# A change to a kernel

A Trainium2 kernel in raw Bass. Each change is traced through the code before it is run; then its result is given, and at the end why.

## The inputs

From the reference program:

~~~python
kernel_name = 'mk_audio_tower_d1_tok_aud1d256_r4_f6013a'
~~~

The reference program's inputs, by name, type and shape:

~~~text
x: float32 [16, 4000]
L0_attn_Wq: float32 [64, 512]
L0_attn_Wk: float32 [64, 512]
L0_attn_Wv: float32 [64, 512]
L0_attn_Wo: float32 [512, 64]
L0_ffn_sW1: float32 [64, 64]
L0_ffn_sb1: float32 [64]
L0_ffn_sW2: float32 [64, 128]
L0_ffn_sb2: float32 [128]
L0_ffn_sW3: float32 [128, 64]
L0_ffn_sb3: float32 [64]
L0_ffn_eW1: float32 [4, 64, 128]
L0_ffn_eb1: float32 [4, 128]
L0_ffn_eW2: float32 [4, 128, 64]
L0_ffn_eb2: float32 [4, 64]
L0_ffn_eW3: float32 [4, 64, 64]
L0_ffn_eb3: float32 [4, 64]
L0_ffn_gW: float32 [64, 4]
L0_ffn_gb: float32 [4]
~~~

## The kernel

This version passes the check below. Parts that the changes do not touch are left out, as marked.

~~~python
from contextlib import ExitStack
import numpy as np
import concourse.bass as bass
from concourse import mybir
ALU = mybir.AluOpType
ACT = mybir.ActivationFunctionType
F32 = mybir.dt.float32
F16 = mybir.dt.float16
I32 = mybir.dt.int32
AX_X = mybir.AxisListType.X
NB, NS = 16, 4000
UP, WIN = 4, 64
HOP = WIN // UP
# ... lines 14 to 19 stand in the diff
NG = NB // 2
TB = 2 * P
TG = 2 * TB
# ... lines 23 to 29 stand in the diff
    at, out = 0, {}
    for name, n in sizes:
        out[name] = (at, at + n)
        at += n
    return out, at
CF, NCF = columns([("interp", 128), ("ident", 128), ("dft", 128), ("fold4", 128), ("minus_low", 1)])
CH, NCH = columns([("ident", 128), ("spread", 4 * 128)])
WA, NWA = columns([("q", H * F), ("k", H * F), ("v", H * F), ("o", H * F)])
WF, NWF = columns([("w1", E * 128 + F), ("gate", E), ("w2", E * F), ("w2s", 2 * 128), ("w3", 3 * F),
                   ("b1", E + 1), ("b2", 3), ("gb", E), ("b3", 2 * F)])
NV = 4 * E + 2
KV = 72
def constants():
    a = -0.75
    cf = np.zeros((128, NCF), np.float32)
    cf[:, slice(*CF["ident"])] = np.eye(128)
    for c in range(2):
        for i in range(HOP):
            for j in range(UP):
                for k in range(4):
                    t = abs(j / UP - (k - 1))
                    w = ((a + 2) * t - (a + 3)) * t * t + 1 if t <= 1 else ((a * t - 5 * a) * t + 8 * a) * t - 4 * a
                    cf[c * HOP + i + k, CF["interp"][0] + c * WIN + UP * i + j] += w
    n = np.arange(WIN)
# ... lines 54 to 62 stand in the diff
            cf[k, at + k] += 1
            cf[R, at + k] -= 2 if k else 1
            if k:
                cf[F - k, at + k] += 1
    for c in range(2):
        for v in range(2, 4):
            cf[c * NV + v * E:c * NV + v * E + E, CF["minus_low"][0]] = -1
        cf[c * NV + 4 * E + 1, CF["minus_low"][0]] = -1
    ch = np.zeros((128, NCH), np.float16)
    ch[:, slice(*CH["ident"])] = np.eye(128)
    for pair in range(2):
        for c in range(2):
            for v in range(2):
                for e in range(2):
                    at = CH["spread"][0] + (2 * pair + c) * 128 + e * F
                    ch[c * NV + v * E + 2 * pair + e, at:at + F] = 1
    return cf, ch
def build(nc, x, cf_in, ch_in, wa_in, wf_in, out, y_dram):
    with ExitStack() as ctx:
        def sb(name, shape, dt=F32):
            return ctx.enter_context(nc.sbuf_tensor(name, shape, dt))
        def sem(name):
            return ctx.enter_context(nc.semaphore(name))
        cf = sb("cf", [128, NCF])
        ch = sb("ch", [128, NCH], F16)
        wa = sb("wa", [F, NWA])
        wf = sb("wf", [128, NWF])
        area = sb("area", [128, 3 * NB * P + 2 * NB * F])
        tapsT = area[:, 0:NB * P]
        poly = area[:, NB * P:2 * NB * P]
        gauss = area[:, 2 * NB * P:3 * NB * P]
# ... lines 94 to 112 stand in the diff
        outW = sb("outW", [128, 2, F])
        XT = sb("XT", [128, 3, TG], F16)
        YP = sb("YP", [128, 2, 2, 2, TG], F16)
        YS = sb("YS", [128, 3, H, TG], F16)
        probs = sb("probs", [P, 3, 4, TB])
        ZS = sb("ZS", [128, 2, 2, TG])
        AO = sb("AO", [128, TB])
        h2 = sb("h2", [P, NB * 2, F])
# ... lines 121 to 133 left out
        w16 = sb("w16", [P, NB, KV], F16)
        WT = sb("WT", [KV, NB, P], F16)
# ... lines 136 to 138 left out
        ps = ctx.enter_context(nc.psum_tensor("ps", [128, 8, 512], F32))
        def half_bank(n, rows, tiles):
            return ps[0:rows, n, :].bitcast(F16)[:, 0:tiles * 128].rearrange("p (t n) -> p t n", t=tiles)
        ident = cf[:, slice(*CF["ident"])]
# ... lines 143 to 156 stand in the diff
        xt_mm, xt_cp, y_mm, y_hi, y_lo = (sem(s) for s in ("xt_mm", "xt_cp", "y_mm", "y_hi", "y_lo"))
        y_out = [[sem(f"y_out{i}_{k}") for k in range(2)] for i in range(2)]
        y_in = [[sem(f"y_in{i}_{k}") for k in range(2)] for i in range(3)]
        yd_mm, yd_hi, yd_lo = (sem(s) for s in ("yd_mm", "yd_hi", "yd_lo"))
        s_mm, s_act, z_mm, z_cp = (sem(s) for s in ("s_mm", "s_act", "z_mm", "z_cp"))
        ao_mm, ao_cp, ta_mm, h2_done = (sem(s) for s in ("ao_mm", "ao_cp", "ta_mm", "h2_done"))
        mirrored, packed = sem("mirrored"), sem("packed")
        ln_dve, ln_pool, x2s_done, x2t_mm, x2t_cp = (sem(s) for s in ("ln_dve", "ln_pool", "x2s_done", "x2t_mm", "x2t_cp"))
        w1_split, gate_mm, gate_dve, gate_act, b3_hi = (
            sem(s) for s in ("w1_split", "gate_mm", "gate_dve", "gate_act", "b3_hi"))
        route_done, wt_mm, wt_cp = (sem(s) for s in ("route_done", "wt_mm", "wt_cp"))
        l1_mm, l1_act, l1_dve, l2_mm, l2_act = (sem(s) for s in ("l1_mm", "l1_act", "l1_dve", "l2_mm", "l2_act"))
        wb_mm, mix_done, l3_mm, fo_cp, to_mm, res_done = (
            sem(s) for s in ("wb_mm", "mix_done", "l3_mm", "fo_cp", "to_mm", "res_done"))
# ... lines 171 to 186 stand in the diff
                    stage_read(sp, g - 3, k)
                sp.wait_ge(y_lo, 2 * g + k - 1)
                sp.dma_start(y_dram[g % 3][:, :, k, :], YP[:, g % 2, :, k, :]).then_inc(y_out[g % 2][k], 16)
            def read_back(g, k):
                sp.wait_ge(y_out[g % 2][k], 16 * ((g + 1) // 2))
                if g >= 3:
                    sp.wait_ge(s_mm, 8 * (g - 3) + 4 * (k + 1))
                stage = y_dram[g % 3]
                for hl in range(2):
                    for copy in range(2):
                        row = 64 * hl + R * copy
                        src = bass.AP(stage.tensor, stage.offset + (2 * hl + k) * TG,
                                      [[4 * TG, R], [R * 4 * TG, 4], [1, TG]])
                        sp.dma_start(YS[row:row + R, g % 3, 4 * k:4 * k + 4, :], src).then_inc(y_in[g % 3][k], 16)
# ... lines 201 to 205 left out
            for g in range(NG):
                sp.wait_ge(res_done, g + 1)
                sp.dma_start(out[2 * g:2 * g + 2, 0:NW - 1, :].rearrange("b (p c) f -> p b (c f)", c=2),
                             res[0:P - 1, g % 2].rearrange("p b c f -> p b (c f)")).then_inc(out_done[g % 2], 16)
                sp.dma_start(out[2 * g:2 * g + 2, NW - 1, :].rearrange("(a b) f -> a b f", a=1),
                             res[P - 1:P, g % 2, :, 0, :]).then_inc(out_done[g % 2], 16)
            for k in range(2):
                sp.wait_ge(out_done[k], 32 * (NG // 2))
        @block.tensor
        def _(pe):
            mm = nc.tensor.matmul
            def keep_warm(count):
                for _ in range(count):
# ... lines 219 to 236 stand in the diff
                           start=True, stop=True)
# ... lines 238 to 262 stand in the diff
                    pe.wait_ge(const16_in, 16)
                else:
                    pe.wait_ge(xs_pool, g)
                if g >= 1:
                    pe.wait_ge(xt_cp, g)
                if g >= 4:
# ... lines 269 to 275 stand in the diff
                                                ident16[0:P, 0:P])
                t.then_inc(xt_mm, 1)
            def y_project(g, k):
# ... lines 279 to 285 stand in the diff
                    last = mm(ps[R * i:R * i + R, 6, 0:TG], scoreP[:, k, i, :], XT[:, g % 3, :],
                              start=True, stop=True)
                last.then_inc(y_mm, 1)
# ... lines 289 to 299 stand in the diff
                g, t = divmod(n, 8)
                (bb, half), cj = unit_of[t // 2], t % 2
# ... lines 302 to 305 left out
                for j in range(2):
                    if g == 0:
                        pe.wait_ge(yd_lo, 4 * half + 2 * j + 2)
                    for c in range(4):
                        k0, k1 = R * c, min(R * c + R, P)
                        last = mm(ps[k0:k1, 2 * (n % 2) + j, 0:TG].rearrange("p (h n) -> p h n", h=2),
# ... lines 312 to 314 left out
                last.then_inc(s_mm, 1)
            def mix(n):
# ... lines 317 to 319 left out
                keys = P - cj
                pe.wait_ge(s_act, n + 1)
# ... lines 322 to 328 stand in the diff
                              start=(cj == 0), stop=(cj == 1))
                last.then_inc(z_mm, 1)
            def attn_out(g):
                pe.wait_ge(z_cp, 4 * g + 4)
                for half in range(2):
                    for c in range(2):
                        for o in range(2):
                            at = F * c + R * o
                            z = ZS[:, g % 2, half, :].rearrange("p (b c n) -> p b c n", b=2, c=2)[:, :, c, :]
                            last = mm(ps[at:at + R, 7, 0:TB].rearrange("p (b n) -> p b n", b=2),
                                      outW[:, half, R * o:R * o + R], z, start=(half == 0), stop=(half == 1))
                last.then_inc(ao_mm, 1)
            def attn_out_T(g):
                pe.wait_ge(ao_cp, g + 1)
                for bb in range(2):
                    for c in range(4):
                        q0, q1 = R * c, min(R * c + R, P)
                        last = mm(ps[q0:q1, 7, bb * 128:(bb + 1) * 128], AO[:, bb * P + q0:bb * P + q1], ident,
                                  start=True, stop=True)
                last.then_inc(ta_mm, 1)
            def x2_transpose(g):
# ... lines 350 to 353 left out
                xt = half_bank(7, 128, 4)
                for i in range(4):
                    for c in range(4):
                        last = nc.tensor.transpose(xt[R * c:R * c + R, i, 0:P], x2s[:, g % 2, i, R * c:R * c + R],
                                                   ident16[0:P, 0:P])
                last.then_inc(x2t_mm, 1)
            def gates(r):
                bank = 6 + r
# ... lines 362 to 365 left out
                for i in range(NB):
                    row = NB * r + i
                    last = mm(ps[0:P, bank, 2 * i * E:2 * (i + 1) * E],
                              X2T[:, row // 4, (row % 4) * P:(row % 4 + 1) * P],
                              wg[:].rearrange("p k e -> p (k e)"), start=True, stop=True)
                last.then_inc(gate_mm, 1)
            def routing_T(r):
                pe.wait_ge(route_done, r + 1)
                pe.wait_ge(w16_set, 1)
                wt = half_bank(6 + r, KV, 8)
                for b in range(8):
# ... lines 377 to 397 stand in the diff
                    y_project(2, n - 7)
                if t == (3 if g == 1 else 0) and 1 <= g < NG - 2:
                    x_transpose(g + 2)
                if t == (4 if g == 1 else 1) and 1 <= g < NG - 2:
                    y_project(g + 2, 0)
                if t == (5 if g == 1 else 3) and 1 <= g < NG - 2:
                    y_project(g + 2, 1)
                if t == (4 if g == 1 else 2) and g >= 1:
                    if g + 2 < NG:
                        pe.wait_ge(xt_cp, g + 3)
# ... lines 408 to 418 left out
            def layer1(g, e):
# ... lines 420 to 426 left out
                for k, w in enumerate((w1h, w1l)):
                    for c in range(2):
                        if e < E:
                            last = mm(ps[F * c:F * c + F, n % 3, 0:TG], w[:, e * 128 + F * c:e * 128 + F * c + F],
                                      X2T[:, g, :], start=(k == 0), stop=(k == 1))
                        else:
                            last = mm(ps[F * c:F * c + F, n % 3, 0:TB].rearrange("p (b n) -> p b n", b=2),
# ... lines 434 to 437 left out
            def layer2(g, k):
# ... lines 439 to 441 left out
                if k < 2:
# ... lines 443 to 445 left out
                    for j in range(2):
                        e = 2 * k + j
                        last = mm(ps[F * j:F * j + F, 3 + n % 2, 0:TG],
                                  wf[:, WF["w2"][0] + e * F:WF["w2"][0] + (e + 1) * F], H1[:, g % 2, e, :],
                                  start=True, stop=True)
                else:
                    pe.wait_ge(l1_dve, 2 * g + 2)
                    for c in range(2):
                        for m in range(2):
                            at = WF["w2s"][0] + c * 128 + F * m
                            o = ps[F * m:F * m + F, 3 + n % 2, 0:TG].rearrange("p (b c n) -> p b c n", b=2, c=2)
                            last = mm(o[:, :, c, :], wf[:, at:at + F],
# ... lines 458 to 460 left out
            def spread(g, k):
# ... lines 462 to 466 left out
                for c in range(2):
                    for e in range(2):
                        at = CH["spread"][0] + (2 * k + c) * 128 + F * e
                        o = ps[F * e:F * e + F, 5, 0:TG].rearrange("p (b c n) -> p b c n", b=2, c=2)[:, :, c, :]
                        last = mm(o, ch[0:KV, at:at + F], WT[:, 2 * g:2 * g + 2, :], start=True, stop=True)
# ... lines 472 to 487 left out
            def result_T(g):
                pe.wait_ge(fo_cp, g + 1)
                for bb in range(2):
                    for c in range(2):
                        q0, q1 = F * c, min(F * c + F, P)
                        last = mm(ps[q0:q1, OUT_BANK[g], bb * 128:(bb + 1) * 128],
# ... lines 494 to 547 left out
        dve1_at = {}
        gate_at = {}
        class Steps:
            def __init__(self, eng, s):
                self.eng, self.s, self.n = eng, s, 0
            def done(self, ins):
                ins.then_inc(self.s, 1)
                self.n += 1
                return self.n
            def wait(self, n=None):
                self.eng.wait_ge(self.s, self.n if n is None else n)
        @block.vector
# ... lines 560 to 612 stand in the diff
                st.wait(st.done(v.tensor_reduce(norm[:, 0, rows], of[:, rows, 0:NBIN], AX_X, ALU.add)))
                st.done(v.scalar_tensor_tensor(norm[:, 2, rows], norm[:, 0, rows], 2.0, norm[:, 1, rows],
                                               ALU.mult, ALU.subtract))
# ... lines 616 to 660 stand in the diff
                if g >= 3:
                    dve.wait_ge(y_out[g % 2][k], 16 * ((g - 1) // 2))
                if g >= 2:
                    v.tensor_copy(YP[:, g % 2, 0, k, :], ps[:, 6, 0:TG]).then_inc(y_hi, 1)
                dve.wait_ge(y_hi, m + 1)
                v.tensor_tensor(YP[:, g % 2, 1, k, :], ps[:, 6, 0:TG], YP[:, g % 2, 0, k, :],
                                ALU.subtract).then_inc(y_lo, 1)
# ... lines 668 to 679 left out
            def add_attention(g):
# ... lines 681 to 683 left out
                v.scalar_tensor_tensor(h2[:, rows, :], ps[0:P, 7, 0:4 * F].rearrange("p (t f) -> p t f", f=F), 0.0,
                                       tok[:, rows, :], ALU.max, ALU.add).then_inc(h2_done, 1)
# ... lines 686 to 741 left out
            def gate_gap(r):
                gst.wait()
# ... lines 744 to 749 left out
            def gate_rows(r):
# ... lines 751 to 759 left out
                gst.done(v.tensor_tensor(wv[:, :, :, E:2 * E], weight, wv[:, :, :, 0:E], ALU.subtract))
                v.tensor_tensor(wv[:, :, :, 3 * E:4 * E], weight, wv[:, :, :, 0:E], ALU.subtract).then_inc(route_done, 1)
            def routing_take(r):
                dve.wait_ge(wt_mm, r + 1)
                v.tensor_copy(WT[:, 8 * r:8 * r + 8, :], half_bank(6 + r, KV, 8)[:, :, 0:P]).then_inc(wt_cp, 1)
            def head_low(h):
                dve.wait_ge(yd_hi, h + 1)
# ... lines 767 to 789 stand in the diff
            centre(later)
            z_take(0, 1)
            dve.wait_ge(square_done, 1)
            total(later, masked)
            variance(later)
            z_take(0, 2)
            x_take(2)
            y_take(2, 0)
# ... lines 798 to 905 left out
                if g == 3:
                    routing_take(1)
# ... lines 908 to 980 stand in the diff
                fn(gt[:, 2], gt[:, 0], ACT.Sigmoid, scale=-1.0).then_inc(gate_act, 1)
            def gap_sigmoids(r):
                act.wait_ge(gate_dve, gate_at["gap", r])
                fn(gs[:, 5], gs[:, 4], ACT.Sigmoid).then_inc(gate_act, 1)
                fn(gs[:, 6], gs[:, 4], ACT.Sigmoid, scale=-1.0).then_inc(gate_act, 1)
            for n in range(8 * NG):
                act.wait_ge(s_mm, n + 1)
                if n >= 3:
                    act.wait_ge(z_mm, n - 2)
# ... lines 990 to 1003 stand in the diff
                    gap_sigmoids(0)
            def relu1(g, e):
# ... lines 1006 to 1009 left out
                fn(H1[:, g % 2, e, :], ps[:, n % 3, 0:TG], ACT.Relu,
                   bias=wf[:, WF["b1"][0] + e:WF["b1"][0] + e + 1]).then_inc(l1_act, 1)
            def relu2(g, k):
# ... lines 1013 to 1016 left out
                dst = H2r[:, g % 2, k, :] if k < 2 else H2[:, g % 2, 2, :]
                fn(dst, ps[:, 3 + n % 2, 0:TG], ACT.Relu,
                   bias=wf[:, WF["b2"][0] + k:WF["b2"][0] + k + 1]).then_inc(l2_act, 1)
# ... lines 1020 to 1031 left out
        def _(pool):
            v = nc.gpsimd
            v.memset(warm[:], 0.0).then_inc(warm_set, 1)
# ... lines 1035 to 1051 stand in the diff
                v.tensor_tensor(norm[:, 4, rows], norm[:, 3, rows], half_neg[0:P, rows],
                                ALU.pow).then_inc(rstd_done, 1)
            def split_rows(g):
                rows = slice(4 * g, 4 * g + 4)
                pool.wait_ge(rstd_done, min(g + 1, 5))
                v.tensor_tensor(xn[:, rows, :], mag[:, rows, 0:R],
                                norm[:, 4, rows].unsqueeze(2).broadcast_to([P, 4, R]), ALU.mult).then_inc(xn_pool, 1)
                high, low, twice = parts(rows)
# ... lines 1060 to 1062 left out
                v.tensor_tensor(low, twice, high, ALU.subtract).then_inc(xs_pool, 1)
            def norm2(g):
                pool.wait_ge(ln_dve, 3 * g + 2)
                v.tensor_tensor(lnsq[:], ln[:], ln[:], ALU.mult).then_inc(ln_pool, 1)
                pool.wait_ge(ln_dve, 3 * g + 3)
                v.tensor_scalar(lnst[:, 3, :], lnst[:, 2, :], 1.0 / F, EPS, ALU.mult, ALU.add).then_inc(ln_pool, 1)
# ... lines 1069 to 1071 left out
                v.tensor_tensor(x2[:], ln[:], lnst[:, 4, :].unsqueeze(2).broadcast_to([P, 4, F]),
                                ALU.mult).then_inc(ln_pool, 1)
                pool.wait_ge(ln_pool, 5 * g + 4)
                if g >= 2:
                    pool.wait_ge(x2t_mm, g - 1)
                v.tensor_copy(x2s[:, g % 2, :, 0:F], x2[:]).then_inc(ln_pool, 1)
# ... lines 1078 to 1089 stand in the diff
            pool.wait_ge(w1_split, 1)
            v.tensor_tensor(w1l[:], wf[:, 0:E * 128 + F + E], w1h[:], ALU.subtract).then_inc(w1_split, 1)
            b3 = wf[0:KV, slice(*WF["b3"])]
            v.tensor_copy(b3h[:], b3).then_inc(b3_hi, 1)
            pool.wait_ge(b3_hi, 1)
            v.tensor_scalar(b3h[:], b3h[:], cf[0:KV, slice(*CF["minus_low"])], None, ALU.mult).then_inc(b3_hi, 1)
            pool.wait_ge(b3_hi, 2)
            v.tensor_tensor(b3s[:], b3h[:], b3, ALU.add).then_inc(w1_split, 1)
# ... lines 1098 to 1106 left out
            for rows in (slice(0, 12), later):
                pool.wait_ge(dve1, dve1_at["token", later.start if rows == later else third.start])
                v.tensor_copy(tok[:, rows, NBIN:F], tok[:, rows, NBIN - 2:0:-1]).then_inc(mirrored, 1)
# ... lines 1110 to 1114 left out
def stacked(*blocks):
    return np.concatenate([a for a, n in blocks for _ in range(n)], axis=0)
def kernel(**inputs):
    import concourse.bacc as bacc
    from concourse.bass_utils import run_bass_kernel_spmd
    a = {k: np.asarray(v) for k, v in inputs.items()}
# ... lines 1121 to 1127 stand in the diff
        wf[rows:rows + block.shape[0], c0:c0 + block.shape[1]] = block
    for half in range(2):
# ... lines 1130 to 1144 left out
    put("gb", 0, 0, np.broadcast_to(ffn["gb"][None, :], (128, E)))
    last_bias = stacked((ffn["eb3"], 4), (ffn["sb3"][None, :], 2))
    for c in range(2):
# ... lines 1148 to 1155 stand in the diff
    out = nc.dram_tensor("tower_out", (NB, NW, F), F32, kind="ExternalOutput").ap()
    y_stage = [nc.dram_tensor(f"y_stage{i}", (128, 2, 2, TG), F16, kind="Internal").ap() for i in range(3)]
    build(nc, *aps, out, y_stage)
    r = run_bass_kernel_spmd(nc, [arrays], core_ids=[0])
    return r.results[0]["tower_out"]
~~~

## The check

Each version is built for the chip and then run in the instruction-level simulator with its race detector on. The run must end, and the outputs must be finite and agree with the reference within bounds. A version can fail by a data race, a semaphore race, a deadlock, NaN or inf, wrong values, a read of memory that it has not written, or a refusal by the build. The simulator fills memory that was never written with NaN and refuses most reads of bytes that still belong to an earlier tile.

## Change 1, to the kernel above

~~~diff
--- before.py
+++ after.py
@@ -14,6 +14,7 @@
 NW = (UP * (NS - 1) + 1 - WIN) // WIN + 1
 P = (NW + 1) // 2
 TAP = 2 * HOP + 3
+TAPS = 36
 NBIN = WIN // 2 + 1
 F, H, E = WIN, 8, 4
 R = F // 2
@@ -23,7 +24,7 @@
 QSCALE = 64.0
 SCORE_SCALE = float(F) ** 0.5 / QSCALE
 ALPHA, BETA = 0.12, 0.9
-HEAD_BANK = (2, 3, 5, 6, 4, 7, 5, 4)
+HEAD_BANK = (2, 3, 4, 5, 7, 4, 5, 7)
 EPS = 1e-5
 OUT_BANK = (NG - 1) * (6,) + (7,)
 def columns(sizes):
@@ -54,9 +55,9 @@
     for c in range(2):
         at = CF["dft"][0] + c * WIN
         for k in range(NBIN):
-            cf[c * WIN + n, at + k] = np.cos(2 * np.pi * n * k / WIN)
+            cf[c * WIN + n, at + k] = 0.5 * np.cos(2 * np.pi * n * k / WIN)
         for k in range(1, NBIN - 1):
-            cf[c * WIN + n, at + NBIN + k - 1] = np.sin(2 * np.pi * n * k / WIN)
+            cf[c * WIN + n, at + NBIN + k - 1] = 0.5 * np.sin(2 * np.pi * n * k / WIN)
     for r in range(4):
         at = CF["fold4"][0] + r * R
         for k in range(R):
@@ -94,19 +95,19 @@
         spec2 = area[0:P, 3 * NB * P:].rearrange("p (t f) -> p t f", f=F)
         H1 = area[:, 0:2 * (E + 1) * TG].rearrange("p (s e n) -> p s e n", s=2, e=E + 1)
         H2 = area[:, 2 * (E + 1) * TG:2 * (E + 4) * TG].rearrange("p (s k n) -> p s k n", s=2, k=3)
-        mag = sb("mag", [P, NB * 2, NBIN])
+        square7 = sb("square7", [128, NB * P])
+        mag = sb("mag", [P, NB * 2, NBIN + 1])
         masked = sb("masked", [P, NB * 2, NBIN])
         dist = sb("dist", [P, NB * 2, NBIN])
         tok = sb("tok", [P, NB * 2, F])
-        stat = sb("stat", [P, 2, NB * 2])
         norm = sb("norm", [P, 8, NB * 2])
         xn = sb("xn", [P, NB * 2, R])
         xs = sb("xs", [P, NB * 2, 4 * R], F16)
         half_neg = sb("half_neg", [128, 2 * NB])
         warm = sb("warm", [128, 128], F16)
         idle = sb("idle", [1, 1])
-        wqT = sb("wqT", [F, H, 128])
-        wkT = sb("wkT", [F, H, R])
+        wqT = sb("wqT", [128, H // 2, 128])
+        wkT = sb("wkT", [128, H // 2, R])
         wvT = sb("wvT", [F, H, R])
         scoreW = sb("scoreW", [128, H, 4, R], F16)
         scoreP = sb("scoreP", [128, 2, 4, R], F16)
@@ -143,14 +144,14 @@
         ident16 = ch[:, slice(*CH["ident"])]
         interp_in, const_in, const16_in, attn_w_in, ffn_w_in = (
             sem(s) for s in ("interp_in", "const_in", "const16_in", "attn_w_in", "ffn_w_in"))
-        taps_in = [sem(f"taps_in{q}") for q in range(4)]
+        taps_in = [sem(f"taps_in{q}") for q in range(2)]
         w16_set = sem("w16_set")
-        warm_set, idle_set, pad_set, interp_mm, gsq_done, gauss_done, poly_dve, poly_act, sum_pool, sum_dve = (
-            sem(s) for s in ("warm_set", "idle_set", "pad_set", "interp_mm", "gsq_done", "gauss_done", "poly_dve",
-                             "poly_act", "sum_pool", "sum_dve"))
-        level_pool, over_pool, masked_pool = (sem(s) for s in ("level_pool", "over_pool", "masked_pool"))
+        warm_set, idle_set, interp_mm, gsq_done, gauss_done, poly_done, sum_done = (
+            sem(s) for s in ("warm_set", "idle_set", "interp_mm", "gsq_done", "gauss_done", "poly_done", "sum_done"))
         dft_mm, sq_done, act1, dve1 = (sem(s) for s in ("dft_mm", "sq_done", "act1", "dve1"))
-        wfold_mm, wfold_cp, wprod_mm, wprod_cp = (sem(s) for s in ("wfold_mm", "wfold_cp", "wprod_mm", "wprod_cp"))
+        wfold_mm, vfold_mm, wq_cp, wk_cp, wv_cp, wprod_mm, wprod_hi, wprod_lo, wout_mm, wout_cp = (
+            sem(s) for s in ("wfold_mm", "vfold_mm", "wq_cp", "wk_cp", "wv_cp", "wprod_mm", "wprod_hi", "wprod_lo",
+                             "wout_mm", "wout_cp"))
         xn_pool = sem("xn_pool")
         xs0_done, xs_pool, half_set, square_done, rstd_done = (
             sem(s) for s in ("xs0_done", "xs_pool", "half_set", "square_done", "rstd_done"))
@@ -171,16 +172,14 @@
         out_done = [sem("out_done0"), sem("out_done1")]
         block = ctx.enter_context(nc.Block())
         first, others, third, later = slice(0, 8), slice(8, 2 * NB), slice(8, 12), slice(12, 2 * NB)
-        middle, last = slice(8, 20), slice(20, 2 * NB)
+        second, rest = slice(8, 16), slice(16, 2 * NB)
         unit_of = [(bb, half) for half in range(2) for bb in range(2)]
         def stage_read(eng, g, k):
             eng.wait_ge(y_in[g % 3][k], 64 * ((g - 1) // 3 + 1))
         @block.sync
         def _(sp):
-            for q in range(4):
-                cols = slice(4 * q * P, 4 * (q + 1) * P)
-                sp.wait_ge(pad_set, q + 1)
-                sp.dma_start(tapsT[0:TAP, cols], x[:, cols]).then_inc(taps_in[q], 16)
+            for i, cols in enumerate((slice(0, 4 * P), slice(4 * P, NB * P))):
+                sp.dma_start(tapsT[0:TAPS, cols], x[:, cols]).then_inc(taps_in[i], 16)
             sp.dma_start(wf[:], wf_in).then_inc(ffn_w_in, 16)
             def send(g, k):
                 if g >= 4:
@@ -219,18 +218,16 @@
                     mm(ps[:, 0, :].rearrange("p (a n) -> p a n", a=4), warm[:],
                        warm[:].unsqueeze(1).broadcast_to([128, 4, 128]), start=True, stop=True)
             pe.wait_ge(warm_set, 1)
-            keep_warm(8)
+            keep_warm(5)
             pe.wait_ge(interp_in, 16)
             for q in range(4):
-                pe.wait_ge(taps_in[q], 16)
-                mm(ps[:, 4 + q, 0:4 * P], cf[:, slice(*CF["interp"])], tapsT[:, 4 * q * P:4 * (q + 1) * P],
+                if q < 2:
+                    pe.wait_ge(taps_in[q], 16)
+                mm(ps[:, 4 + q, 0:4 * P], cf[0:TAPS, slice(*CF["interp"])], tapsT[0:TAPS, 4 * q * P:4 * (q + 1) * P],
                    start=True, stop=True).then_inc(interp_mm, 1)
             pe.wait_ge(const_in, 16)
             for q in range(4):
-                if q < 2:
-                    pe.wait_ge(sum_pool, q + 1)
-                else:
-                    pe.wait_ge(sum_dve, q - 1)
+                pe.wait_ge(sum_done, q + 1)
                 for i in range(4):
                     b = 4 * q + i
                     t = mm(ps[0:P, q, i * 128:(i + 1) * 128], poly[:, b * P:(b + 1) * P], cf[:, slice(*CF["dft"])],
@@ -238,25 +235,33 @@
                 t.then_inc(dft_mm, 1)
             pe.wait_ge(attn_w_in, 16)
             fold4 = cf[0:F, slice(*CF["fold4"])]
+            for p in range(H // 2):
+                mm(ps[:, 4, p * 128:(p + 1) * 128], wa[:, WA["q"][0] + p * 128:WA["q"][0] + (p + 1) * 128], fold4,
+                   start=True, stop=True)
+            for p in range(H // 2):
+                t = mm(ps[:, 5, p * R:(p + 1) * R], wa[:, WA["k"][0] + p * 128:WA["k"][0] + (p + 1) * 128],
+                       fold4[:, 0:R], start=True, stop=True)
+            t.then_inc(wfold_mm, 1)
+            pe.wait_ge(sq_done, 4)
             for h in range(H):
-                mm(ps[0:F, 4 + h // 4, (h % 4) * 128:(h % 4 + 1) * 128],
-                   wa[:, WA["q"][0] + h:WA["q"][1]:H], fold4, start=True, stop=True)
+                t = mm(ps[0:F, 3, h * R:(h + 1) * R], wa[:, WA["v"][0] + h * F:WA["v"][0] + (h + 1) * F],
+                       fold4[:, 0:R], start=True, stop=True)
+            t.then_inc(vfold_mm, 1)
+            pe.wait_ge(wq_cp, 1)
+            pe.wait_ge(wk_cp, 1)
             for h in range(H):
-                mm(ps[0:F, 6, h * R:(h + 1) * R], wa[:, WA["k"][0] + h:WA["k"][1]:H], fold4[:, 0:R],
-                   start=True, stop=True)
-            for h in range(H):
-                t = mm(ps[0:F, 7, h * R:(h + 1) * R], wa[:, WA["v"][0] + h:WA["v"][1]:H], fold4[:, 0:R],
+                k0 = F * (h % 2)
+                t = mm(ps[:, 6 + h % 2, (h // 2) * 128:(h // 2 + 1) * 128].rearrange("p (r f) -> p r f", r=4),
+                       wqT[k0:k0 + F, h // 2, :], wkT[k0:k0 + F, h // 2, :].unsqueeze(1).broadcast_to([F, 4, R]),
                        start=True, stop=True)
-            t.then_inc(wfold_mm, 1)
-            pe.wait_ge(wfold_cp, 3)
-            for h in range(H):
-                mm(ps[:, 4 + h // 4, (h % 4) * 128:(h % 4 + 1) * 128].rearrange("p (r f) -> p r f", r=4), wqT[:, h, :],
-                   wkT[:, h, :].unsqueeze(1).broadcast_to([F, 4, R]), start=True, stop=True)
+            t.then_inc(wprod_mm, 1)
+            pe.wait_ge(wv_cp, 1)
             for h in range(H):
                 at = R * (h % 4)
-                t = mm(ps[at:at + R, 6, (h // 4) * F:(h // 4 + 1) * F], wvT[:, h, :],
+                t = mm(ps[at:at + R, 2, (h // 4) * F:(h // 4 + 1) * F], wvT[:, h, :],
                        wa[:, WA["o"][0] + h * F:WA["o"][0] + (h + 1) * F], start=True, stop=True)
-            t.then_inc(wprod_mm, 1)
+            t.then_inc(wout_mm, 1)
+            keep_warm(8)
             def x_transpose(g):
                 if g == 0:
                     pe.wait_ge(xs0_done, 1)
@@ -269,7 +274,7 @@
                     pe.wait_ge(h2_done, g - 3)
                 if g >= 5:
                     pe.wait_ge(x2t_cp, g - 4)
-                xt = half_bank(7, 128, 4)
+                xt = half_bank(7 if g else 1, 128, 4)
                 for i in range(4):
                     for c in range(4):
                         t = nc.tensor.transpose(xt[R * c:R * c + R, i, 0:P], xs[:, 4 * g + i, R * c:R * c + R],
@@ -279,7 +284,6 @@
                 pe.wait_ge(xt_cp, g + 1)
                 if g == 1 and k == 0:
                     pe.wait_ge(packed, 1)
-                    pe.wait_ge(yd_lo, 4)
                 else:
                     pe.wait_ge(y_lo, 2 * g + k - 2)
                 for i in range(4):
@@ -289,11 +293,12 @@
             def y_direct(h):
                 if h == 0:
                     pe.wait_ge(xt_cp, 1)
-                    pe.wait_ge(wprod_cp, 4)
-                if h == 5:
+                    pe.wait_ge(wprod_lo, 2)
+                    pe.wait_ge(wout_cp, 1)
+                if h == 4:
                     pe.wait_ge(xt_cp, 2)
-                if h >= 6:
-                    pe.wait_ge(yd_lo, 3 if h == 6 else 5)
+                if h >= 5:
+                    pe.wait_ge(yd_lo, h - 2)
                 mm(ps[:, HEAD_BANK[h], 0:TG], scoreW[:, h].rearrange("p r f -> p (r f)"), XT[:, 0, :],
                    start=True, stop=True).then_inc(yd_mm, 1)
             def scores(n):
@@ -322,7 +327,9 @@
                 if cj == 0 and 4 * g + u >= 2:
                     pe.wait_ge(z_cp, 4 * g + u - 1)
                 if n == 0:
-                    pe.wait_ge(yd_lo, H)
+                    pe.wait_ge(yd_lo, 6)
+                if n == 2:
+                    pe.wait_ge(yd_lo, 7)
                 for hh in range(4):
                     last = mm(ps[R * hh:R * hh + R, 4 + bb, half * TB:(half + 1) * TB],
                               xn[0:keys, 4 * g + 2 * bb + cj, :], probs[0:keys, n % 3, hh, :],
@@ -377,21 +384,20 @@
                     last = nc.tensor.transpose(wt[:, b, 0:P], w16[:, 8 * r + b, :], ident16[0:P, 0:P])
                 last.then_inc(wt_mm, 1)
             x_transpose(0)
-            for h in range(5):
+            for h in range(4):
                 y_direct(h)
             x_transpose(1)
+            y_project(1, 0)
             for n in range(8 * NG):
                 g, t = divmod(n, 8)
                 scores(n)
                 if n >= 2:
                     mix(n - 2)
                 if n == 0:
-                    y_direct(5)
-                    y_project(1, 0)
-                    y_direct(6)
+                    for h in range(4, 7):
+                        y_direct(h)
+                    y_project(1, 1)
                     y_direct(7)
-                if n == 1:
-                    y_project(1, 1)
                 if n == 6:
                     x_transpose(2)
                 if n in (7, 8):
@@ -560,53 +566,54 @@
         def _(dve):
             v = nc.vector
             for q in range(4):
-                v.memset(tapsT[:, 4 * q * P:4 * (q + 1) * P], 0.0).then_inc(pad_set, 1)
-            r = 0.5 ** 0.5
-            for q in range(2):
                 cols = slice(4 * q * P, 4 * (q + 1) * P)
                 dve.wait_ge(gsq_done, q + 1)
-                v.tensor_scalar(poly[:, cols], ps[:, 4 + q, 0:4 * P], 1.3, r, ALU.add, ALU.mult).then_inc(poly_dve, 1)
-                dve.wait_ge(poly_dve, 2 * q + 1)
-                v.tensor_tensor(poly[:, cols], poly[:, cols], poly[:, cols], ALU.mult).then_inc(poly_dve, 1)
-            for q in (2, 3):
-                cols = slice(4 * q * P, 4 * (q + 1) * P)
-                dve.wait_ge(poly_act, q - 1)
+                v.scalar_tensor_tensor(poly[:, cols], ps[:, 4 + q, 0:4 * P], 4.0, square7[:, cols],
+                                       ALU.mult, ALU.add).then_inc(poly_done, 1)
+                dve.wait_ge(poly_done, q + 1)
                 dve.wait_ge(gauss_done, q + 1)
-                v.tensor_tensor(poly[:, cols], poly[:, cols], gauss[:, cols], ALU.add).then_inc(sum_dve, 1)
+                v.scalar_tensor_tensor(poly[:, cols], poly[:, cols], 1.2, gauss[:, cols],
+                                       ALU.add, ALU.add).then_inc(sum_done, 1)
             st = Steps(dve, dve1)
-            def wide(row, rows, n, of=stat):
+            def wide(row, rows, n, of):
                 return of[:, row, rows].unsqueeze(2).broadcast_to([P, rows.stop - rows.start, n])
-            for rows in (first, others):
-                dve.wait_ge(sq_done, 1 if rows == first else 4)
+            def peaks(rows):
+                return mag[:, rows, NBIN:NBIN + 1].broadcast_to([P, rows.stop - rows.start, NBIN])
+            def power(rows, q):
+                dve.wait_ge(sq_done, q)
                 dve1_at["power", rows.start] = st.done(
                     v.tensor_tensor(spec2[:, rows, 1:NBIN - 1], spec2[:, rows, 1:NBIN - 1],
                                     spec2[:, rows, NBIN:F], ALU.add))
-            for i, rows in enumerate((first, others)):
-                dve.wait_ge(act1, i + 1)
-                dve1_at["peak", rows.start] = st.done(
-                    v.tensor_reduce(stat[:, 0, rows], mag[:, rows, :], AX_X, ALU.max))
-                if rows == first:
-                    st.wait()
-                    dve1_at["over"] = st.done(
-                        v.scalar_tensor_tensor(masked[:, rows, :], wide(0, rows, NBIN), -ALPHA, mag[:, rows, :],
-                                               ALU.mult, ALU.add))
+            def over(rows):
+                dve1_at["over", rows.start] = st.done(
+                    v.scalar_tensor_tensor(masked[:, rows, :], peaks(rows), -ALPHA, mag[:, rows, 0:NBIN],
+                                           ALU.mult, ALU.add))
             def distance(rows):
+                st.wait(st.done(v.tensor_tensor(masked[:, rows, :], masked[:, rows, :], mag[:, rows, 0:NBIN], ALU.mult)))
                 dve1_at["dist", rows.start] = st.done(
-                    v.scalar_tensor_tensor(dist[:, rows, :], wide(0, rows, NBIN), -BETA, masked[:, rows, :],
+                    v.scalar_tensor_tensor(dist[:, rows, :], peaks(rows), -BETA, masked[:, rows, :],
                                            ALU.mult, ALU.add))
-            def clip(rows):
-                st.done(v.scalar_tensor_tensor(masked[:, rows, :], wide(0, rows, NBIN), BETA, masked[:, rows, :],
-                                               ALU.mult, ALU.min))
+            power(first, 1)
+            st.wait()
+            dve1_at["peak"] = st.done(
+                v.tensor_reduce(spec2[:, first, NBIN], spec2[:, first, 0:NBIN], AX_X, ALU.max))
+            power(second, 2)
+            power(rest, 4)
+            dve.wait_ge(act1, 1)
+            over(first)
+            dve.wait_ge(wfold_mm, 1)
+            v.tensor_copy(wqT[:].rearrange("p a n -> p (a n)"), ps[:, 4, :]).then_inc(wq_cp, 1)
+            dve.wait_ge(act1, 2)
+            st.wait(st.done(v.tensor_reduce(mag[:, others, NBIN], mag[:, others, 0:NBIN], AX_X, ALU.max)))
+            over(others)
             dve.wait_ge(act1, 3)
-            st.wait(st.done(v.tensor_tensor(masked[:, first, :], masked[:, first, :], mag[:, first, :], ALU.mult)))
             distance(first)
-            clip(first)
-            dve.wait_ge(wfold_mm, 1)
-            v.tensor_copy(wqT[:].rearrange("p (a h) n -> p a (h n)", a=2), ps[0:F, 4:6, :]).then_inc(wfold_cp, 1)
+            dve.wait_ge(act1, 4)
+            distance(others)
             def soft_minimum(rows):
                 st.wait()
                 dve1_at["token", rows.start] = st.done(
-                    v.tensor_tensor(tok[:, rows, 0:NBIN], masked[:, rows, :], dist[:, rows, :], ALU.add))
+                    v.tensor_tensor(tok[:, rows, 0:NBIN], masked[:, rows, :], dist[:, rows, :], ALU.subtract))
             def total(rows, of):
                 st.wait()
                 st.done(v.tensor_tensor(norm[:, 1, rows], of[:, rows, 0], of[:, rows, R], ALU.add))
@@ -616,45 +623,39 @@
             def centre(rows):
                 st.wait()
                 dve1_at["centred", rows.start] = st.done(
-                    v.scalar_tensor_tensor(mag[:, rows, :], wide(2, rows, NBIN, norm), -1.0 / F,
+                    v.scalar_tensor_tensor(mag[:, rows, 0:NBIN], wide(2, rows, NBIN, norm), -1.0 / F,
                                            tok[:, rows, 0:NBIN], ALU.mult, ALU.add))
             def square(rows):
                 st.wait()
-                st.done(v.tensor_tensor(masked[:, rows, :], mag[:, rows, :], mag[:, rows, :], ALU.mult))
+                st.done(v.tensor_tensor(masked[:, rows, :], mag[:, rows, 0:NBIN], mag[:, rows, 0:NBIN], ALU.mult))
             def variance(rows):
                 st.wait()
                 dve1_at["variance", rows.start] = st.done(
                     v.tensor_scalar(norm[:, 3, rows], norm[:, 2, rows], 1.0 / F, EPS, ALU.mult, ALU.add))
-            dve.wait_ge(act1, 6)
+            dve.wait_ge(act1, 5)
             soft_minimum(first)
             total(first, tok)
             centre(first)
             square(first)
             total(first, masked)
             variance(first)
-            dve.wait_ge(act1, 7)
-            n = st.done(v.tensor_tensor(masked[:, last, :], masked[:, last, :], mag[:, last, :], ALU.mult))
-            dve.wait_ge(masked_pool, 1)
-            st.wait(n)
-            distance(others)
+            dve.wait_ge(wprod_hi, 1)
+            for k in range(2):
+                low = scoreW[F:128].rearrange("p (i k) r f -> p k i (r f)", k=2)[:, k]
+                v.scalar_tensor_tensor(low, ps[F:128, 6 + k, :].rearrange("p (i n) -> p i n", i=4), QSCALE, low,
+                                       ALU.mult, ALU.subtract).then_inc(wprod_lo, 1)
             rows = slice(0, 4)
             dve.wait_ge(rstd_done, 1)
             st.wait(st.done(v.tensor_tensor(xn[:, rows, :], mag[:, rows, 0:R], wide(4, rows, R, norm), ALU.mult)))
             high, low, twice = parts(rows)
             st.wait(st.done(v.tensor_copy(high, twice)))
             v.tensor_tensor(low, twice, high, ALU.subtract).then_inc(xs0_done, 1)
-            dve.wait_ge(wprod_cp, 2)
-            for k in range(2):
-                v.scalar_tensor_tensor(scoreW[F:128, 4 * k:4 * k + 4].rearrange("p h r f -> p (h r f)"),
-                                       ps[F:128, 4 + k, :], QSCALE,
-                                       scoreW[F:128, 4 * k:4 * k + 4].rearrange("p h r f -> p (h r f)"),
-                                       ALU.mult, ALU.subtract).then_inc(wprod_cp, 1)
             def x_take(g):
                 dve.wait_ge(xt_mm, g + 1)
                 if g >= 3:
                     dve.wait_ge(s_mm, 8 * (g - 2))
                 v.tensor_copy(XT[:, g % 3, :].rearrange("p (t n) -> p t n", t=4),
-                              half_bank(7, 128, 4)[:, :, 0:P]).then_inc(xt_cp, 1)
+                              half_bank(7 if g else 1, 128, 4)[:, :, 0:P]).then_inc(xt_cp, 1)
             def y_take(g, k):
                 m = 2 * g + k - 2
                 dve.wait_ge(y_mm, m + 1)
@@ -767,23 +768,24 @@
                 v.tensor_tensor(YS[F:128, 0, h, :], ps[F:128, HEAD_BANK[h], 0:TG], YS[F:128, 0, h, :],
                                 ALU.subtract).then_inc(yd_lo, 1)
             x_take(0)
-            clip(others)
-            for h in range(4):
-                head_low(h)
+            head_low(0)
+            head_low(1)
             x_take(1)
-            dve.wait_ge(act1, 10)
+            head_low(2)
+            head_low(3)
+            y_take(1, 0)
+            head_low(4)
+            dve.wait_ge(act1, 6)
             soft_minimum(third)
-            head_low(4)
+            head_low(5)
             total(third, tok)
-            head_low(5)
+            head_low(6)
+            y_take(1, 1)
+            head_low(7)
             centre(third)
-            head_low(6)
-            y_take(1, 0)
             square(third)
-            head_low(7)
             total(third, masked)
             variance(third)
-            y_take(1, 1)
             soft_minimum(later)
             z_take(0, 0)
             total(later, tok)
@@ -908,73 +910,64 @@
         @block.scalar
         def _(act):
             n_interp = CF["interp"][1]
-            act.dma_start(cf[:, 0:n_interp], cf_in[:, 0:n_interp]).then_inc(interp_in, 16)
+            act.dma_start(cf[0:TAPS, 0:n_interp], cf_in[0:TAPS, 0:n_interp]).then_inc(interp_in, 16)
             act.dma_start(cf[:, n_interp:], cf_in[:, n_interp:]).then_inc(const_in, 16)
             act.dma_start(wa[:], wa_in).then_inc(attn_w_in, 16)
             act.dma_start(ch[:], ch_in).then_inc(const16_in, 16)
             fn = nc.scalar.activation
-            r = 0.5 ** 0.5
-            def gauss_square(q):
+            for q in range(4):
+                cols = slice(4 * q * P, 4 * (q + 1) * P)
                 act.wait_ge(interp_mm, q + 1)
-                fn(gauss[:, 4 * q * P:4 * (q + 1) * P], ps[:, 4 + q, 0:4 * P], ACT.Square, bias=-0.7).then_inc(gsq_done, 1)
-            def gauss_exp(q):
-                cols = slice(4 * q * P, 4 * (q + 1) * P)
+                fn(square7[:, cols], ps[:, 4 + q, 0:4 * P], ACT.Square, bias=-0.7).then_inc(gsq_done, 1)
                 act.wait_ge(gsq_done, q + 1)
-                fn(gauss[:, cols], gauss[:, cols], ACT.Exp, bias=float(np.log(0.5)), scale=-0.5).then_inc(gauss_done, 1)
-            def poly_square(q):
-                fn(poly[:, 4 * q * P:4 * (q + 1) * P], ps[:, 4 + q, 0:4 * P], ACT.Square,
-                   bias=1.3 * r, scale=r).then_inc(poly_act, 1)
-            gauss_square(0)
-            gauss_exp(0)
-            gauss_square(1)
-            gauss_square(2)
-            gauss_exp(1)
-            poly_square(2)
-            gauss_exp(2)
-            gauss_square(3)
-            poly_square(3)
-            gauss_exp(3)
-            act.wait_ge(idle_set, 1)
-            fn(idle[:], idle[:], ACT.Sqrt)
-            for q in range(4):
+                fn(gauss[:, cols], square7[:, cols], ACT.Exp, scale=-0.5).then_inc(gauss_done, 1)
+            def spectrum_square(q):
                 act.wait_ge(dft_mm, q + 1)
                 fn(spec2[:, 8 * q:8 * q + 8, :], ps[0:P, q, :].rearrange("p (t f) -> p t f", f=F),
                    ACT.Square).then_inc(sq_done, 1)
-            for rows in (first, others):
-                act.wait_ge(dve1, dve1_at["power", rows.start])
-                fn(mag[:, rows, :], spec2[:, rows, 0:NBIN], ACT.Sqrt).then_inc(act1, 1)
-            def distance_terms(rows, n):
+            spectrum_square(0)
+            spectrum_square(1)
+            act.wait_ge(idle_set, 1)
+            fn(idle[:], idle[:], ACT.Sqrt)
+            spectrum_square(2)
+            spectrum_square(3)
+            act.wait_ge(dve1, dve1_at["peak"])
+            fn(mag[:, first, :], spec2[:, first, 0:NBIN + 1], ACT.Sqrt).then_inc(act1, 1)
+            act.wait_ge(dve1, dve1_at["power", rest.start])
+            fn(mag[:, others, 0:NBIN], spec2[:, others, 0:NBIN], ACT.Sqrt).then_inc(act1, 1)
+            fn(idle[:], idle[:], ACT.Sigmoid)
+            def mask(rows):
+                act.wait_ge(dve1, dve1_at["over", rows.start])
+                fn(masked[:, rows, :], masked[:, rows, :], ACT.Sigmoid).then_inc(act1, 1)
+            def distance_plus(rows):
                 act.wait_ge(dve1, dve1_at["dist", rows.start])
-                fn(dist[:, rows, :], dist[:, rows, :], ACT.Abs).then_inc(act1, 1)
-                act.wait_ge(act1, n + 1)
-                fn(dist[:, rows, :], dist[:, rows, :], ACT.Sigmoid).then_inc(act1, 1)
-            def distance_log(rows, n):
-                act.wait_ge(act1, n + 2)
-                fn(dist[:, rows, :], dist[:, rows, :], ACT.Ln).then_inc(act1, 1)
-            act.wait_ge(dve1, dve1_at["over"])
-            fn(masked[:, first, :], masked[:, first, :], ACT.Sigmoid).then_inc(act1, 1)
+                fn(dist[:, rows, :], dist[:, rows, :], ACT.Softplus).then_inc(act1, 1)
+            mask(first)
             act.wait_ge(wfold_mm, 1)
-            for dst, bank in ((wkT, 6), (wvT, 7)):
-                fn(dst[:].rearrange("p h n -> p (h n)"), ps[0:F, bank, 0:H * R], ACT.Copy).then_inc(wfold_cp, 1)
-            distance_terms(first, 3)
-            distance_log(first, 3)
-            act.wait_ge(over_pool, 1)
-            fn(masked[:, others, :], masked[:, others, :], ACT.Sigmoid).then_inc(act1, 1)
+            fn(wkT[:].rearrange("p a n -> p (a n)"), ps[:, 5, 0:H // 2 * R], ACT.Copy).then_inc(wk_cp, 1)
+            mask(others)
+            fn(idle[:], idle[:], ACT.Softplus)
+            distance_plus(first)
+            distance_plus(others)
+            act.wait_ge(vfold_mm, 1)
+            fn(wvT[:].rearrange("p h n -> p (h n)"), ps[0:F, 3, 0:H * R], ACT.Copy).then_inc(wv_cp, 1)
             act.wait_ge(wprod_mm, 1)
-            fn(scoreW[:].rearrange("p (a h) r f -> p a (h r f)", a=2), ps[:, 4:6, :], ACT.Copy,
-               scale=QSCALE).then_inc(wprod_cp, 1)
-            fn(outW[:].rearrange("p a f -> p (a f)"), ps[:, 6, 0:2 * F], ACT.Copy).then_inc(wprod_cp, 1)
-            distance_terms(others, 7)
-            distance_log(others, 7)
+            fn(scoreW[:].rearrange("p (i k) r f -> p k i (r f)", k=2), ps[:, 6:8, :].rearrange("p k (i n) -> p k i n", i=4),
+               ACT.Copy, scale=QSCALE).then_inc(wprod_hi, 1)
+            fn(idle[:], idle[:], ACT.Sigmoid)
+            act.wait_ge(wout_mm, 1)
+            fn(outW[:].rearrange("p a f -> p (a f)"), ps[:, 2, 0:2 * F], ACT.Copy).then_inc(wout_cp, 1)
             def second_high(k):
                 act.wait_ge(y_mm, k + 1)
                 fn(YP[:, 1, 0, k, :], ps[:, 6, 0:TG], ACT.Copy).then_inc(y_hi, 1)
             def head_high(h):
                 act.wait_ge(yd_mm, h + 1)
                 fn(YS[:, 0, h, :], ps[:, HEAD_BANK[h], 0:TG], ACT.Copy).then_inc(yd_hi, 1)
-            for h in range(5):
+            for h in range(4):
                 head_high(h)
-            fn(idle[:], idle[:], ACT.Sigmoid)
+            second_high(0)
+            head_high(4)
+            head_high(5)
             def gate_sigmoids(r):
                 act.wait_ge(gate_dve, gate_at["logits", r])
                 fn(gt[:, 1], gt[:, 0], ACT.Sigmoid).then_inc(gate_act, 1)
@@ -990,14 +983,12 @@
                 fn(probs[:, n % 3].rearrange("p (j h) n -> p j (h n)", j=2), ps[0:P, 2 * (n % 2):2 * (n % 2) + 2, 0:TG],
                    ACT.Sigmoid, scale=SCORE_SCALE).then_inc(s_act, 1)
                 if n == 0:
-                    for h in range(5, H):
-                        head_high(h)
-                    second_high(0)
-                if n == 1:
+                    head_high(6)
                     second_high(1)
-                if n == 5:
+                    head_high(7)
+                if n == 6:
                     act.wait_ge(dve1, dve1_at["centred", later.start])
-                    fn(masked[:, later, :], mag[:, later, :], ACT.Square).then_inc(square_done, 1)
+                    fn(masked[:, later, :], mag[:, later, 0:NBIN], ACT.Square).then_inc(square_done, 1)
                 if n == 8 * (NG - 2) + 4:
                     gate_sigmoids(0)
                 if n == 8 * (NG - 1) + 7:
@@ -1035,17 +1026,6 @@
             v.memset(half_neg[:], -0.5).then_inc(half_set, 1)
             v.memset(idle[:], 0.0).then_inc(idle_set, 1)
             v.memset(w16[:, :, 2 * NV:KV], 0.0).then_inc(w16_set, 1)
-            for q in range(2):
-                cols = slice(4 * q * P, 4 * (q + 1) * P)
-                pool.wait_ge(poly_dve, 2 * q + 2)
-                pool.wait_ge(gauss_done, q + 1)
-                v.tensor_tensor(poly[:, cols], poly[:, cols], gauss[:, cols], ALU.add).then_inc(sum_pool, 1)
-            def wide(row, rows, n, of=stat):
-                return of[:, row, rows].unsqueeze(2).broadcast_to([P, rows.stop - rows.start, n])
-            pool.wait_ge(dve1, dve1_at["peak", others.start])
-            v.tensor_scalar(stat[:, 1, others], stat[:, 0, others], -ALPHA, None, ALU.mult).then_inc(level_pool, 1)
-            pool.wait_ge(level_pool, 1)
-            v.tensor_tensor(masked[:, others, :], wide(1, others, NBIN), mag[:, others, :], ALU.add).then_inc(over_pool, 1)
             pool.wait_ge(half_set, 1)
             def inverse_deviation(rows, of):
                 pool.wait_ge(dve1, dve1_at["variance", of.start])
@@ -1078,12 +1058,10 @@
                 pool.wait_ge(ln_pool, 5 * g + 5)
                 v.tensor_tensor(x2s[:, g % 2, :, F:2 * F], x2[:], x2s[:, g % 2, :, 0:F],
                                 ALU.subtract).then_inc(x2s_done, 1)
-            pool.wait_ge(act1, 7)
-            v.tensor_tensor(masked[:, middle, :], masked[:, middle, :], mag[:, middle, :], ALU.mult).then_inc(masked_pool, 1)
             inverse_deviation(slice(0, 4), first)
             inverse_deviation(slice(4, 8), first)
             split_rows(1)
-            pool.wait_ge(wprod_cp, 4)
+            pool.wait_ge(wprod_lo, 2)
             v.tensor_copy(scoreP[:], scoreW[:, :, 0, :].rearrange("p (k i) r -> p k i r", k=2)).then_inc(packed, 1)
             pool.wait_ge(ffn_w_in, 16)
             v.tensor_copy(w1h[:], wf[:, 0:E * 128 + F + E]).then_inc(w1_split, 1)
@@ -1121,7 +1099,8 @@
     ffn = {k[len("L0_ffn_"):]: v for k, v in a.items() if k.startswith("L0_ffn_")}
     f32 = np.float32
     wo = a["L0_attn_Wo"].reshape(F, H * F)
-    wa = np.concatenate([a["L0_attn_Wq"], a["L0_attn_Wk"], a["L0_attn_Wv"], wo], axis=1)
+    by_head = [a["L0_attn_W" + c].reshape(F, F, H).transpose(0, 2, 1).reshape(F, H * F) for c in "qkv"]
+    wa = np.concatenate([*by_head, wo], axis=1)
     wf = np.zeros((128, NWF), f32)
     def put(name, at, rows, block):
         c0 = WF[name][0] + at
@@ -1148,8 +1127,10 @@
         put("b3", c * F, c * NV, last_bias)
     cf, ch = constants()
     padded = np.pad(a["x"], ((0, 0), (1, 2 * HOP)), mode="edge")
-    taps = np.stack([padded[:, s:s + 2 * HOP * P:2 * HOP] for s in range(TAP)])
-    arrays = {"x_in": np.ascontiguousarray(taps.reshape(TAP, NB * P)), "cf_in": cf, "ch_in": ch,
+    taps = np.zeros((TAPS, NB, P), f32)
+    for s in range(TAP):
+        taps[s] = padded[:, s:s + 2 * HOP * P:2 * HOP]
+    arrays = {"x_in": taps.reshape(TAPS, NB * P), "cf_in": cf, "ch_in": ch,
               "wa_in": np.ascontiguousarray(wa), "wf_in": wf}
     nc = bacc.Bacc("TRN2", target_bir_lowering=False, num_devices=1)
     aps = [nc.dram_tensor(n, v.shape, mybir.dt.from_np(v.dtype), kind="ExternalInput").ap() for n, v in arrays.items()]
~~~

### Trace

1. Hunks in order.
- Constants: `TAPS = 36`; `HEAD_BANK = (2,3,4,5,7,4,5,7)`; DFT entries halved.
- Buffers: `square7` new, `mag` one column wider, `stat` gone, `wqT`/`wkT` on 128 partitions; semaphores split.
- SP: two tap DMAs, no `pad_set`.
- PE: interp with K=36; folds into banks 4, 5, 3; score product into banks 6, 7; out product into bank 2; `keep_warm(8)` on bank 0; `x_transpose(0)` into bank 1; new waits and order for `y_direct`, `y_project`, `mix`.
- DVE: polynomial, peak, `over`, `distance`, low parts, new order.
- ACT: Square/Exp, Softplus, copies reordered.
- Pool: three blocks removed; `wprod_lo` wait.
- Host: head-major weights, 36 tap rows.

2. Sizes. NW = (15997−64)//64+1 = 249, P = 125, TG = 500, R = 32, NBIN = 33. `square7` adds 8000 B per partition; the total cannot be formed, since allocations are left out.

3. Unwritten bytes. Interp reads `tapsT[0:TAPS]` and `cf[0:TAPS, interp]`, both DMA-written; the largest row is 16+15+3 = 34 and host row 35 is zero. q=2,3 are covered by `taps_in[1]`, waited at q=1. `mag[:, first, NBIN]` comes from the Sqrt over `0:NBIN + 1`, `mag[:, others, NBIN]` from the reduce before `over(others)`.

4. Values. Old: 0.5(x+1.3)² + 0.5·exp(−0.5(x−0.7)²). New: (x−0.7)²+4x+1.2 = x²+2.6x+1.69 = (x+1.3)², plus exp, halved by the DFT: equal. Old token: min(m,βp) + ln σ(|d|) with d = m−βp; new: m − softplus(d). For d>0 both are βp − ln(1+e^−d); for d<0 both are m − ln(1+e^d). Head h sits in bank 6+h%2, column h//2, read as `(i k)` = 2i+k: matching. Whether Softplus is among the shipped tables, the Trainium skill does not say.

5. Banks 4..7, ACT against DVE. DVE reads after `gsq_done, q + 1`, ACT's only read of that bank. Folds into 4 and 5 follow `sum_done` 4, hence every DVE read. Bank 3 fold waits `sq_done, 4`. Banks 6, 7: the product follows the same `sum_done`. Bank 2 out product follows `sq_done, 4` and `wv_cp`. `keep_warm(8)` on bank 0 and the transpose into bank 1 follow `sq_done, 4` as well. DVE's read of 6, 7 waits `wprod_hi`.

6. `power(second, 2)` covers rows 8:16, q=1; `power(rest, 4)` rows 16:32. Does the peak overwrite column 33 before `power(first)` reads it? `st.wait()` stands between. `dve1` counts: power 1, peak 2, second 3, rest 4; the Sqrt of `others` waits 4, covering 3. `act1`: sqrt 1, 2; mask 3, 4; Softplus 5, 6; DVE waits 1..6 match these.

7. Direct heads. h=0..3 wait `wprod_lo, 2` (bank 6/7, `scoreW`) and `wout_cp` (bank 2). Banks 3, 4, 5: `wout_cp` comes after `wv_cp` was waited on PE, and `wq_cp`/`wk_cp` likewise. h=4, bank 7: waits `xt_cp, 2`, after `x_take(1)`. h=5 bank 4 waits `yd_lo` 3 (head 2); h=6 bank 5 waits 4 (head 3); h=7 bank 7 waits 5 (head 4). `x_transpose(1)` into bank 7 follows `wprod_lo, 2`, waited at h=0.

8. `scores(0)` writes banks 0, 1 after `yd_lo` 2, 4 (banks 2/3 at n=1 are then free; bank 1 freed by `xt_cp` 1). For half=1 it waits 6, 8. `mix(0)` writes bank 4 after `yd_lo` 6 (head 5); n=2 is bb=1, bank 5, waits 7 (head 6). `x_transpose(2)` at n=6 into bank 7: `scores(6)` is half=1, j=1 waits `yd_lo` 8, so head 7 is read out.

9. Deadlock? PE order: heads 0..3, `x_transpose(1)`, `y_project(1,0)`, `scores(0)`, heads 4..6, `y_project(1,1)`, head 7. DVE: `head_low(2)` follows `x_take(1)`, which needs only `xs_pool` 1 from Pool's `split_rows(1)`, itself needing `rstd_done` 2 from `variance(first)`. `y_project(1,0)` needs `packed`, after `wprod_lo`. ACT: `head_high(4)`, `head_high(5)` precede the n=0 sigmoid; PE's heads 4, 5 need `xt_cp` 2 and `yd_lo` 3, no `s_act`. `y_project(1,1)` waits `y_lo` 1 from `y_take(1,0)`, which needs `second_high(0)`, issued earlier. `scores(1)` comes after. No cycle appears; waits at the head of `scores` are left out.

10. Bank 6, `y_project(1,0)` lost `yd_lo, 4`; no head uses bank 6 now, and `packed` implies `wprod_lo` 2. The removed wait is covered.

11. Same-engine neighbours on ACT. Three new `fn(idle[:], idle[:], ...)` read and write `idle` in place: Sqrt, Sigmoid, Softplus, Sigmoid. None carries an increment. The Trainium skill, page VectorE: DVE Perf Modes, states that a same-engine read-after-write is unsafe without a semaphore or an intervening instruction, ScalarE included. Sqrt→Sigmoid: between lie incrementing activations, and the wait on `dve1` "power rest" follows `sq_done` 4, signalled by a later ACT instruction; the Trainium skill, page PSUM, gives the ScalarE queue as strict FIFO, so that chain closes it. Sigmoid→Softplus: `mask(others)` waits "over others", which follows `act1` 2, the Sqrt issued just before the idle Sigmoid, not after it. ACT's other waits there, "over first" and `wfold_mm`, depend on no ACT instruction later than the Sigmoid. So no semaphore orders the Sigmoid's write of `idle` with the Softplus's read; three instructions intervene. Softplus→Sigmoid: `wprod_mm` needs `wk_cp`, earlier than Softplus; `vfold_mm` needs `sq_done` 4; "dist others" follows `act1` 4, `mask(others)`, also earlier. Again unordered by semaphore.

12. DVE neighbours. `over(first)` then `distance(first)`: the write of `masked` reaches ACT via `dve1`, returns via `act1` 3. `distance(first)`'s second read of `masked` precedes `soft_minimum`'s `st.wait()`. `centre(first)` overwrites `mag` after `st.wait()` and `act1` 5. Reduce into `mag[:, others, NBIN]` is waited before `over(others)`. The low split waits `wprod_hi`; the k=0 and k=1 halves are disjoint heads. Pool's `scoreP` copy waits `wprod_lo` 2.

13. Operands. The `scoreW` view per k has dims i and (r f), r f contiguous: legal. Row tiles: h odd uses partitions 64..127 into bank 7, h even rows 0..63 into bank 6, so different row tiles use different banks. The next out product writes bank 2. `poly` op takes one PSUM input. Low op: inputs PSUM and SBUF, both from partition 64.

14. Weighing. Values, counts, banks and waits close. The one open place is step 11: two read-after-write pairs on the single element `idle` on ACT with no semaphore chain. On the chip the intervening instructions make it harmless, but nothing in the semaphore order joins the pairs, and this holds on every schedule. Softplus support is a lesser unknown that would surface at build. The forecast is a data race on `idle`, first at the Softplus reading the Sigmoid's write.

Verdict before the run: it fails with a data race (chance of passing: 42 in 100).

### Result

The version failed with a data race.

~~~text
RaceCondition: Single-core race (core 0)
READ(idle) without proper synchronization with prior op WRITE(idle) which is Activation instruction #20, but this READ is only synchronized with Activation instructions through #19.
Prior Instruction I-3085 : ACT Activation out=[dt.float32@idle_set:[[1, 1], [1, 1]]] in=[dt.float32@idle_set:[[1, 1], [1, 1]], 0, 1, 0] func=ActivationFunctionType.Sigmoid 
Current Instruction I-3092 : ACT Activation out=[dt.float32@idle_set:[[1, 1], [1, 1]]] in=[dt.float32@idle_set:[[1, 1], [1, 1]], 0, 1, 0] func=ActivationFunctionType.Softplus 
~~~

## Trying a fix

Step 11 found this: Activation #20, instruction I-3085, is the added Sigmoid on `idle`; the READ is Softplus I-3092, ordered only through #19. Both links, Sigmoid to Softplus and Softplus to the last Sigmoid, need a completion increment and a wait; `idle_set` supplies them.

~~~diff
--- before.py
+++ after.py
@@ -936,5 +936,5 @@
             act.wait_ge(dve1, dve1_at["power", rest.start])
             fn(mag[:, others, 0:NBIN], spec2[:, others, 0:NBIN], ACT.Sqrt).then_inc(act1, 1)
-            fn(idle[:], idle[:], ACT.Sigmoid)
+            fn(idle[:], idle[:], ACT.Sigmoid).then_inc(idle_set, 1)
             def mask(rows):
                 act.wait_ge(dve1, dve1_at["over", rows.start])
@@ -947,5 +947,6 @@
             fn(wkT[:].rearrange("p a n -> p (a n)"), ps[:, 5, 0:H // 2 * R], ACT.Copy).then_inc(wk_cp, 1)
             mask(others)
-            fn(idle[:], idle[:], ACT.Softplus)
+            act.wait_ge(idle_set, 2)
+            fn(idle[:], idle[:], ACT.Softplus).then_inc(idle_set, 1)
             distance_plus(first)
             distance_plus(others)
@@ -955,4 +956,5 @@
             fn(scoreW[:].rearrange("p (i k) r f -> p k i (r f)", k=2), ps[:, 6:8, :].rearrange("p k (i n) -> p k i n", i=4),
                ACT.Copy, scale=QSCALE).then_inc(wprod_hi, 1)
+            act.wait_ge(idle_set, 3)
             fn(idle[:], idle[:], ACT.Sigmoid)
             act.wait_ge(wout_mm, 1)
~~~

Pool's memset brings `idle_set` to 1, the first idle Sigmoid to 2 and the Softplus to 3, so each wait names the preceding write. Both new increments follow ACT's wait for 1, and each wait follows its own producer, so neither a semaphore race nor a deadlock should arise. No space is added. Later code that the stop hid, chiefly the direct heads, and the Softplus values remain the risk; a pass is likely. Chance of passing: 77 in 100.

The patched version passed the check.

The run confirms that the two waits satisfy the check with the change kept whole, and that the build and the simulator accept Softplus; the patched version was not run on a chip. The patch cures the reported pair by real completion order. The third hunk answers a pair that no message reported and was not tested alone. No other printed line needs mending.

## Why change 1 failed

The rule, applied by the check's message, is that a read on ScalarE must be synchronized with the earlier write even on the same engine; queue order alone does not count. In the passing kernel the in-place Sqrt and Sigmoid were ordered by ACT's waits, such as `act.wait_ge(act1, n + 1)`, that lead back to activations issued between them.

On the printed lines only the checker objects: none of them reads `idle` beyond the dummy calls, so, unless a left-out line reads it, a stale read on a chip would reach no output (not run).

The trace in hindsight. Step 11 decided it, naming the Sigmoid and Softplus pair and the chain ending at `act1` 2.

Step 11, "Three new": there are four calls, two more than before. Step 11, "ScalarE included": the Trainium skill, page VectorE: DVE Perf Modes, measures, for ScalarE, an accumulator output used as `scale`, and gives the intervening-instruction remedy for a DVE op. Step 14's "intervening instructions make it harmless" therefore lacks support; the unused value is the reason. Step 9, "needs only `xs_pool` 1": `xt_cp` 1, `wprod_lo` 2 and `wout_cp` 1 are also needed.

Steps 8 and 9 rested on left-out lines of `scores` and `mix`.

To carry over. When a raw Bass change adds or moves ScalarE instructions, pair each read of a buffer with the last earlier ScalarE write of the same bytes, and check that an explicit drain stands between them, or that a wait before the read leads back to an increment from the write itself or from a ScalarE compute instruction issued after it. Dummy activations that work in place on a scratch element are no exception.
